# A change to a kernel

A Trainium2 kernel in raw Bass. Each change is traced through the code before it is run; then its result is given, and at the end why.

## The kernel

This version passes the check below. Parts that the changes do not touch are left out, as marked.

~~~python
import concourse.bass as bass
from concourse import mybir
from contextlib import ExitStack
# ... lines 4 to 9 stand in the diff
    N, D = x.shape
    E = src.shape[0]
    L, R = weights.shape[0], weights.shape[1]
    P = 128
    NW = -(-N // P)
    TAIL = N - (NW - 1) * P
    NPAD = NW * P
    KT = D // P
    EP = 125
    EC = E // EP
    assert EP * EC == E
    KH, H = 2, 4
    K = 7
    assert KH * (H - 1) < K <= KH * H
    NDE = E * K // NW
    NT = (E - NDE + NW * (P - 1)) // P
    NT += NT % 2
    DT = (NDE + NW * H * (P - 1)) // P
    DT += (NT + DT) % 2
    NTA = NT + DT
    NB = NW * (1 + H)
# ... lines 31 to 41 stand in the diff
    FEW = 4
    DA = 5
    NOWHERE = 2 * AW
    assert NOWHERE + AW <= 6 * 512
    done_at = [(j + 1) * NT // NW for j in range(NW)]
    NPS = 4
# ... lines 48 to 55 left out
    CW = 5
# ... lines 57 to 63 left out
    count_dram = nc.dram_tensor("count_blocks", (ND, P, AW), f32, kind="Internal").ap()
    ctx = ExitStack()
    with ctx:
        def sb(name, shape, dt=f32):
            return ctx.enter_context(nc.sbuf_tensor(name, shape, dt))
        def sem(name):
            return ctx.enter_context(nc.semaphore(name))
        ident = sb("ident", [P, P])
        ones = sb("ones", [P, P])
# ... lines 73 to 79 stand in the diff
        weight = sb("weight", [P, NT])
        win_i = sb("win_i", [1, NT], i32)
# ... lines 82 to 108 stand in the diff
        gamma_sb = sb("gamma_sb", [P, D])
        beta_sb = sb("beta_sb", [P, D])
        xt = sb("xt", [P, 3, D])
        hout = sb("hout", [P, CW, R * D])
        eps_col = sb("eps_col", [P, 1])
        wstats = sb("wstats", [P, 6])
        wmv = sb("wmv", [P, 2])
# ... lines 116 to 130 stand in the diff
        slots = [msg[:, k, :] for k in range(MSGS)] + [hout[:, CW - 1, k * D:(k + 1) * D]
                                                       for k in range(RING - MSGS)]
        y_win, e_win, x_win = (hout[:, 3, k * D:(k + 1) * D] for k in range(3))
        at = [0]
        def tmp(cols, dt=f32):
# ... lines 136 to 140 left out
        hits = (src_i.bitcast(f16)[:, 0:EC], src_i.bitcast(f16)[:, EC:2 * EC],
# ... lines 142 to 153 left out
        val_a, val_b = record[:, :, 0], record[:, :, 1]
        row = pos.bitcast(i32)
        d_lo, rel_win, pos_hi, pos_lo = tmp(EX), tmp(EX), tmp(EC), tmp(EX)
        rw_flat = tmp(SU * R * NW // 2, f16)
        s_hi, d_place = rw_flat[:, 0:EC], rw_flat[:, EC:2 * EC]
        rw_hot = rw_flat.rearrange("p (b s n) -> p b s n", b=2, s=SB)
        assert at[0] <= 12800
# ... lines 161 to 174 stand in the diff
        begun_ge = flat[0:ND, 2 * NTA + NT:2 * NTA + NT + DT]
        a_i, b_i, c_i, e_i = (msg[:, 4 * k:4 * k + 4, :].rearrange("p a b -> p (a b)")[:, 0:NTA]
                              .bitcast(i32) for k in range(4))
        pairs = [flat[:, k * (P * R + P * KH) // 2:(k + 1) * (P * R + P * KH) // 2].bitcast(f16)
# ... lines 179 to 183 left out
        def small(p, cols, dt=f32, slot=0):
# ... lines 185 to 194 left out
        ident16 = small(NB, NB // 2 + 1, f16)[:, 0:NB]
        ident512 = small(NB, NB // 2 + 1, f16)[:, 0:NB]
        one_col = small(EP, NB, f16)[:, 0:2 * NB - 1]
        tot_col = small(NB, 1)
# ... lines 199 to 204 stand in the diff
        n_tiles = small(P, NB, slot=2)
        d_size = small(P, ND, slot=2)
# ... lines 207 to 210 left out
        size_key = sb("size_key", [P, NW])
        place = sb("place", [P, NW])
        order = sb("order", [P, NW])
# ... lines 214 to 220 left out
        pair_a, pair_b = (msg[:, 4 * k:4 * k + 3, :].rearrange("p a b -> p (a b)")[:, 0:NW * NW]
# ... lines 222 to 228 left out
        psum = ctx.enter_context(nc.psum_tensor("psum", [P, 8 * 512], f32))
        banks = [psum[:, i * 512:(i + 1) * 512] for i in range(8)]
        assert 2 * AW <= 6 * 512 and EC // 2 <= 512
# ... lines 232 to 239 stand in the diff
        w0_ps = (banks[2], banks[3], banks[4])
        sa_ps, sb_ps, cnt_ps, misc_ps, inv_ps = banks[0:2], banks[2:4], banks[4], banks[5], banks[6]
# ... lines 242 to 250 left out
        s_tot = sem("s_tot")
        s_base = sem("s_base")
# ... lines 253 to 269 left out
        s_msg = [sem(f"s_msg{k}") for k in range(RING)]
        s_em = sem("s_em")
        s_mm = sem("s_mm")
        s_acc = sem("s_acc")
# ... lines 274 to 278 left out
        s_ab = sem("s_ab")
        s_sq = sem("s_sq")
# ... lines 281 to 287 stand in the diff
        s_xn = sem("s_xn")
        s_xc = sem("s_xc")
# ... lines 290 to 296 left out
        s_fin = sem("s_fin")
# ... lines 298 to 313 left out
        s_free = sem("s_free")
        s_weight = sem("s_weight")
# ... lines 316 to 322 stand in the diff
        s_out = sem("s_out")
        MM0 = BODY
        ACC0 = NPS
        BUF = 2
# ... lines 327 to 332 stand in the diff
        def window_at(eng, j):
            return nc.values_load_multi_w_load_instructions(
                order_i[0:1, bass.ds(j, 1)], engines=[eng], min_val=0, max_val=NW - 1,
                skip_runtime_bounds_check_because="a window's number is below NW")[1][0]
# ... lines 337 to 344 left out
        def apart(eng):
            eng.sem_inc(s_apart, 1)
        @block.sync
        def _(sp):
            for lst, at_ in ((src, src_i), (dst, dst_i), (etype, typ_i)):
                sp.dma_start(at_, lst.rearrange("(p t) -> p t", p=EP)).then_inc(s_edges, 16)
# ... lines 351 to 355 left out
            sp.dma_start(w0_sb[:, :, :], w0.rearrange("(k p) o -> p k o", p=P)).then_inc(s_w0, 16)
# ... lines 357 to 364 left out
            def load_root(l):
# ... lines 366 to 368 left out
                sp.dma_start(bias_sb[:, :], biases[bass.ds(l, 1), :]).then_inc(s_root, 16)
# ... lines 370 to 377 left out
            x1_view = x1_dram.rearrange("(w p) d -> w p d", p=P)
            h_views = [h.rearrange("(r w p) o -> w p r o", r=R, p=P) for h in h_tables]
            for b in range(2):
                sp.wait_ge(s_scat[b], EC // SU * (16 * SS))
            sp.wait_ge(s_sorted, 1)
            sp.dma_start(placed, placed_rows).then_inc(s_back, 16)
            with sp.Fori(0, NC) as c:
                for j in range(CW):
                    sp.wait_ge(s_h0, c * CW + (j + 1))
                    sp.dma_start(h0_view[bass.ds(c * CW + j, 1), :, :]
                                 .rearrange("w p o -> (w p) o"),
                                 hout[:, j, 0:D]).then_inc(s_hw[j], 16)
# ... lines 390 to 394 left out
            def load_cache(q):
                for i in range(K):
                    c = nc.values_load_multi_w_load_instructions(
                        top_i[0:1, i:i + 1], engines=[mybir.EngineType.SP], min_val=0,
                        max_val=NW - 1,
# ... lines 400 to 409 stand in the diff
            for b in range(ND):
# ... lines 411 to 417 stand in the diff
                    load_cache(q)
                    sp.wait_ge(s_hm, q * NW)
                    if q < L:
                        load_weights(q)
# ... lines 422 to 431 stand in the diff
                        sp.wait_ge(s_xn, j + 1)
                        sp.dma_start(x1_view[bass.ds(v, 1), :, :]
                                     .rearrange("w p d -> (w p) d"),
                                     x_win).then_inc(s_x1w, 16)
                    sp.wait_ge(s_half_out, j * 2 + 2 * (q * NW + 1))
                    sp.dma_start(h_views[(q + 1) % 2][bass.ds(v, 1), :, :, :]
                                 .rearrange("w p r o -> (w p) r o"),
                                 hout[:, 0, :].rearrange("p (r o) -> p r o", r=R)
                                 ).then_inc(s_hs, 16)
                def refill(used, j):
# ... lines 442 to 461 stand in the diff
                w0_, w1 = c * CW, min((c + 1) * CW, NW - 1)
# ... lines 463 to 467 left out
        def _(pool):
# ... lines 469 to 476 left out
            pool.memset(before[:, :], 1.0).then_inc(s_pool, 1)
# ... lines 478 to 485 left out
            pool.memset(flat[:, 0:2 * NTA], 0.0).then_inc(s_clear, 1)
# ... lines 487 to 498 left out
            def gather(q, table, rows):
# ... lines 500 to 505 left out
                for t in range(NT):
                    n = q * NT + t
                    if n >= RING:
                        pool.wait_ge(s_mm, MM0 + n + 1 - RING)
# ... lines 510 to 512 left out
                    ).then_inc(s_msg[n % RING], 16)
            pool.wait_ge(s_h0, NW)
            pool.memset(acc, 0.0).then_inc(s_acc, ACC0)
# ... lines 516 to 519 left out
        def _(pe):
            pe.wait_ge(s_const, 1)
            pe.sem_inc(s_hmm, BUF)
# ... lines 523 to 529 left out
            def multiply_window(w):
# ... lines 531 to 533 left out
                for k in range(KT):
                    mm = pe.matmul(w0_ps[s][:, 0:D], xt[:, s, k * P:(k + 1) * P],
                                   w0_sb[:, k, :], start=(k == 0), stop=(k == KT - 1))
                mm.then_inc(s_hmm, 1)
            def column_counts(w, n, first):
                k = first + w
                pe.wait_ge(s_hit, k + 1)
                for h in range(2):
                    mm = pe.matmul(col_ps[0:n, h, :], one_col[:, NB - 1 - w:NB - 1 - w + n],
                                   in_halves(hits[k % HITS])[:, h, :],
                                   start=(w == 0), stop=(w == n - 1))
                mm.then_inc(s_counted, 1)
# ... lines 546 to 554 stand in the diff
                    transpose_window(w + 1)
                multiply_window(w)
            def count_edges():
                for w in range(NW):
                    column_counts(w, NW, 0)
                pe.wait_ge(s_tot, 1)
                to_all_rows(NW, 256)
                pe.wait_ge(s_x, 32)
# ... lines 563 to 568 stand in the diff
                    column_counts(w, NB, NW)
                    if w % 10 == 9:
# ... lines 571 to 577 stand in the diff
                to = rank_ps[w % 2]
# ... lines 579 to 581 left out
                for h in range(2):
# ... lines 583 to 586 left out
                    mm = pe.matmul(to[0:EP, h, :], ident16[:, w:w + 1].to_broadcast([NB, EP]),
                                   in_halves(first_lo)[:, h, :], start=False, stop=True)
                mm.then_inc(s_counted, 1)
# ... lines 590 to 596 left out
            def window_product(q, n, h, k):
                if h == 0 and k == 0:
                    pe.wait_ge(s_xe, n + (ONE0 + 1))
                    pe.wait_ge(s_w, (q + 1) * (16 * KT))
                mm = pe.matmul(win_ps[h][:, :], xt[:, 0, k * P:(k + 1) * P],
                               w_sb[:, k, 2 * h:2 * h + 2, :].rearrange("p r o -> p (r o)"),
                               start=(k == 0), stop=(k == KT - 1))
                if k == KT - 1:
                    mm.then_inc(s_half, 1)
# ... lines 606 to 614 left out
            def window_work(q, work):
                first = 15 if q else 11
                for j in range(NW):
# ... lines 618 to 623 left out
                    for k in range(KT):
                        put(work, NT if j == NW - 2 else at0 + 7 + 2 * KT + k,
                            lambda n=n, k=k: window_root(q, n, k))
# ... lines 627 to 646 stand in the diff
                if q > 0:
                    pe.wait_ge(s_ev, q * NW + ONE0)
                work = {}
                if q < L:
# ... lines 651 to 654 left out
                for t in range(NT):
                    n = q * NT + t
                    run(work, t)
# ... lines 658 to 664 stand in the diff
                        run(work, late)
            pe.sem_inc(s_mm, MM0)
# ... lines 667 to 679 left out
            for ps, n in sums:
                mm = pe.matmul(ps[:, 0:n], zeros16[0:EP, 0:P], zeros16[0:EP, 0:n],
                               start=True, stop=False)
            mm.then_inc(s_sort_mm, SORT0)
# ... lines 684 to 697 left out
            for ps, n in sums:
                mm = pe.matmul(ps[:, 0:n], zeros16[0:EP, 0:P], zeros16[0:EP, 0:n],
                               start=False, stop=True)
            mm.then_inc(s_sorted, 1)
# ... lines 702 to 710 left out
            def build_counts():
# ... lines 712 to 714 left out
                for t in range(DT):
# ... lines 716 to 726 left out
                    if t:
                        pe.wait_ge(s_free, after & 127)
                        for c in range(KH):
                            mm = end_set(shut + c * R * P if c else shut)
# ... lines 731 to 741 left out
                for c in range(KH):
                    mm = end_set((ND - 1) % 2 * AW + c * R * P)
# ... lines 744 to 749 left out
        def _(act):
# ... lines 751 to 754 left out
            act.sem_inc(s_hs, 16)
            act.sem_inc(s_x1w, 16)
            act.sem_inc(s_hev, BUF)
            act.sem_inc(s_free, 2)
            def copy_transpose(c, j):
                act.wait_ge(s_tp, c * CW + (j + 1))
                act.wait_ge(s_hmm, c * CW + (BUF + j - 1))
                act.copy(xt[:, SLOT[j % CW], :], xt_ps[j % CW % 2][:, 0:D]).then_inc(s_xt, 1)
# ... lines 763 to 778 left out
            def window_exp(m):
                act.wait_ge(s_min, m + 1)
                act.activation(e_win, e_win, ACT.Exp).then_inc(s_exp, 1)
            def window_features(n, v):
                act.wait_ge(s_xn, n + 1)
                act.copy(cols(X, v * D, D), x_win).then_inc(s_xc, 1)
            def window_transposed(n):
                act.wait_ge(s_tw, n + 1)
                act.copy(xt[:, 0, :], win_t_ps[:, 0:D]).then_inc(s_xe, 1)
# ... lines 788 to 793 left out
            def window_root_out(n, v):
                act.wait_ge(s_hm, n + 1)
                act.copy(cols(acc, v * D, D), root_ps[:, 0:D]).then_inc(s_ev, 1)
            def final_sd(j):
                act.wait_ge(s_fin, j * NFIN + 4)
                act.activation(wsd[:, :], wmv[:, 1:2], ACT.Sqrt, bias=eps_col[:, :]
                               ).then_inc(s_fsd, 1)
            def flush_counts():
                for b in range(ND):
# ... lines 803 to 808 left out
                    else:
                        act.wait_ge(s_built, DT)
                    if b >= 2:
                        act.wait_ge(s_stored[b % 2], b // 2 * (16 * KH))
                    for k in range(KH):
                        bank = banks[b % 2 * KH + k]
                        c = act.copy(blocks[b % 2 * KH + k], bank)
                    c.then_inc(s_free, 1)
                for h in range(2):
# ... lines 818 to 831 stand in the diff
                    window_sd(n)
                    if j == NW - 1 and not last:
# ... lines 834 to 843 left out
            def serve_first():
# ... lines 845 to 860 left out
                for t0 in range(0, NT, HALF):
# ... lines 862 to 869 left out
                    for i, t in enumerate(tiles):
                        run(work, t)
                        if t >= BODY:
                            act.wait_ge(s_mm, MM0 + t + 1 - BODY)
# ... lines 874 to 924 left out
        def _(dve):
            steps = [0]
            def done(ins, more=0):
                steps[0] += 1
                ins.then_inc(s_dve, 1)
                dve.wait_ge(s_dve, more + steps[0])
# ... lines 931 to 952 left out
            by_window = (lambda a: a.rearrange("p (w v) -> p w v", v=1)
                         .to_broadcast([P, NW, NW]))
            over_windows = (lambda a: a.rearrange("p (w v) -> p w v", w=1)
# ... lines 956 to 959 left out
            def counted_columns(of, n, first):
# ... lines 961 to 965 left out
                dve.wait_ge(s_counted, first + n)
# ... lines 967 to 973 left out
            done(dve.tensor_scalar(ident512, ident16, float(LOW), None, ALU.mult))
            done(dve.memset(one_col, 0.0))
            done(dve.memset(one_col[:, NB - 1:NB], 1.0))
            counted_columns(s_hi, NW, 0)
# ... lines 978 to 996 stand in the diff
                                   accum_out=tot_d[0:EP, :]))
            dve.sem_inc(s_tot, 1)
            done(dve.tensor_scalar(hits[0], d_place, float(KH), 1.0, ALU.is_gt, ALU.add))
# ... lines 1000 to 1016 stand in the diff
                                   ALU.arith_shift_right))
# ... lines 1018 to 1125 left out
            def lane_part(b, t):
                dve.tensor_tensor(lane_hot[:, b, 0:SM, :], lanes(P, SM),
                                  spread(pos_lo, t, P, SM), ALU.is_equal).then_inc(s_lane, 1)
# ... lines 1129 to 1137 left out
            with dve.Fori(0, EC // SU) as i:
                for b in range(2):
                    t = i * SU + b * SB
                    for m in range(SM):
                        k, n = b * SB + m, b * SM + m
                        dve.wait_ge(s_sort_mm, i * SU + (SORT0 + k + 1 - SU))
                        dve.tensor_scalar(tile_hot[:, n, :], iota16[0:EP, :],
                                          pos_hi[:, bass.ds(t + m, 1)], None,
                                          ALU.is_equal).then_inc(s_hot, 1)
# ... lines 1147 to 1160 left out
            dve.scalar_tensor_tensor(dis[:, :], deg[:, :], 0.0, deg_s[:, :],
                                     ALU.is_gt, ALU.mult).then_inc(s_dis, 1)
# ... lines 1163 to 1170 left out
            def split_values(a, b, c, e):
                done(dve.tensor_scalar(c, b, 0, None, ALU.max))
                done(dve.tensor_scalar(c, c, 7, LOWBITS, ALU.bitwise_and,
                                       ALU.logical_shift_left))
                done(dve.tensor_scalar(e, a, 2, None, ALU.arith_shift_right))
                done(dve.tensor_tensor(c, e, c, ALU.bitwise_or))
# ... lines 1177 to 1194 stand in the diff
                a_s, b_s, c_s, e_s = (v[:, 0:NT] for v in (a_i, b_i, c_i, e_i))
                split_values(a_s, b_s, c_s, e_s)
# ... lines 1197 to 1203 left out
                dve.sem_inc(s_sparse, 1)
# ... lines 1205 to 1214 left out
            for t in range(DT):
# ... lines 1216 to 1219 left out
                dve.tensor_scalar(key_hot[t % OH], iota16[:, 0:R * P], d_key[:, t:t + 1], None,
                                  ALU.is_equal).then_inc(s_oh, 1)
# ... lines 1222 to 1234 left out
            def edge_matrix(q, t):
                n = q * NT + t
                dve.tensor_scalar(emat[:, n % BODY, :], iota[:, 0:P], node[:, t:t + 1],
                                  weight[:, t:t + 1], ALU.is_equal, ALU.mult).then_inc(s_em, 1)
            def add_tiles(q, work):
                for t in range(NT):
# ... lines 1241 to 1247 left out
                    dve.wait_ge(s_acc, ACC0 + n)
                    if q == 0:
                        if t not in early:
                            edge_weights(t, w)
                    elif t + HALF < NT:
# ... lines 1253 to 1259 stand in the diff
                    if at > NT:
                        work[at]()
            def first_work(n, v):
                def after(i):
                    dve.wait_ge(s_first, n * NFIRST + i)
                def scaled():
                    dve.wait_ge(s_acc, ACC0 + done_at[n])
# ... lines 1267 to 1285 left out
            def window_work(q, j, v):
# ... lines 1287 to 1294 left out
                def partial():
                    dve.wait_ge(s_acc, ACC0 + q * NT + done_at[j])
# ... lines 1297 to 1313 left out
                def negative():
                    after(4)
                    dve.tensor_scalar(e_win, y_win, 0.0, None, ALU.min).then_inc(s_min, 1)
# ... lines 1317 to 1329 left out
                def own(i):
                    dve.wait_ge(s_fin, j * NFIN + i)
                def sum_of_layers():
                    after(5)
# ... lines 1334 to 1341 stand in the diff
                    dve.bn_stats(var_in, x_win).then_inc(s_fin, 1)
                    own(3)
                    apart(dve)
                    dve.bn_aggr(wmv[:, :], var_in).then_inc(s_fin, 1)
                def final_inverse():
                    dve.wait_ge(s_fsd, j + 1)
                    dve.reciprocal(wrstd[:, :], wsd[:, :]).then_inc(s_fin, 1)
# ... lines 1349 to 1355 left out
            def dense_added(q, j):
                n, v = q * NW + j, window_at(mybir.EngineType.DVE, j)
                a = cols(acc, v * D, D)
                dve.wait_ge(s_used, (n + 1) * K)
                dve.wait_ge(s_acc, ACC0 + q * NT + done_at[j] - DA)
# ... lines 1361 to 1374 stand in the diff
                    v = window_at(mybir.EngineType.DVE, j)
# ... lines 1376 to 1381 stand in the diff
                    for i in after:
                        steps[done_at[j] + i] = ((lambda j=j: begun(j)) if i == 0 else
# ... lines 1384 to 1395 left out
def kernel(**inputs):
# ... lines 1397 to 1409 left out
    rows = -(-n // 128) * 128
    out = nc.dram_tensor("out_0_dram", (n, d), f32, kind="ExternalOutput").ap()
    h0_table = nc.dram_tensor("h0_table", (rows, d), f32, kind="Internal").ap()
    h_tables = [nc.dram_tensor(f"h_table{i}", (r * rows, d), f32, kind="Internal").ap()
                for i in range(2)]
    inv_dram = nc.dram_tensor("inv_dram", (r * rows // 128, 128), f32, kind="Internal").ap()
    x1_dram = nc.dram_tensor("x1_dram", (rows, d), f32, kind="Internal").ap()
# ... lines 1417 to 1421 left out
~~~

## The check

Each version is built for the chip and then run in the instruction-level simulator with its race detector on. The run must end, and the outputs must be finite and agree with the reference within bounds. A version can fail by a data race, a semaphore race, a deadlock, NaN or inf, wrong values, a read of memory that it has not written, or a refusal by the build. The simulator fills memory that was never written with NaN and refuses most reads of bytes that still belong to an earlier tile. The race detector takes semaphore waits and drains, with what follows from them, as order. Queue order serves between TensorE's matmuls and transposes, except in the row-tile case below; on another engine it does not order a compute instruction's write after an earlier compute instruction's read, whatever the distance. It also counts as data races, when nothing orders them, two engines on one PSUM bank and 32-partition quadrant, reads included; two matmuls from different row tiles of one tiling mode into one bank and quadrant; and two Pool instructions in which different Q7 cores both read or both write the same 16 partitions, the cores being counted from each operand's start partition. A wait on an engine's compute instruction covers its earlier compute instructions. Most reads of SBUF or PSUM bytes last written under another tensor's name are refused, padding included.

## Change 1, to the kernel above

~~~diff
--- before.py
+++ after.py
@@ -4,6 +4,7 @@
 def build_program(nc, x, src, dst, etype, w0, weights, roots, biases, gammas, betas, out,
                   h0_table, h_tables, inv_dram, x1_dram, placed_dram):
     f32, f16, i32 = mybir.dt.float32, mybir.dt.float16, mybir.dt.int32
+    f32r = mybir.dt.float32r
     ALU = mybir.AluOpType
     ACT = mybir.ActivationFunctionType
     AXX = mybir.AxisListType.X
@@ -31,11 +32,13 @@
     ND = NW * H
     HALF = 8
     BODY = 2 * HALF
+    MOST = 1 << 14
+    CAP = MOST - EC
+    HI_MASK = -(1 << 11)
     MSGS = 16
     RING = MSGS + 4
     WINS = 8
     AW = KH * R * P
-    AF = 4
     OH = 4
     HITS = 4
     FB = 22
@@ -73,7 +76,6 @@
         before = sb("before", [EP, EP])
         iota = sb("iota", [P, R * P])
         iota16 = sb("iota16", [P, NTA], f16)
-        g_src = sb("g_src", [P, NT], i32)
         g_rel = sb("g_rel", [P, NT], i32)
         node = sb("node", [P, NT])
         key = sb("key", [P, NT])
@@ -82,27 +84,36 @@
         order_i = sb("order_i", [1, NW], i32)
         dis = sb("dis", [P, NW])
         X = sb("X", [P, NW * D])
-        arena = sb("arena", [P, 12800 + 6400])
-        X1 = arena[:, NW * D:2 * NW * D]
-        KA = NW * D // (R * D)
-        hcache = arena[:, 0:KA * R * D].rearrange("p (c r d) -> p c r d", c=KA, r=R)
-        acc = arena[:, 12800:12800 + NW * D]
+        acc = sb("acc", [P, NW * D])[:, :]
+        early_only = ExitStack()
+        def first(name, shape, dt=f32):
+            return early_only.enter_context(nc.sbuf_tensor(name, shape, dt))
+        arena = first("arena", [P, 12800])
         inv_b = arena[:, 0:R * NPAD]
+        w0_sb = first("w0_sb", [P, KT, D])
+        d_key = first("d_key", [P, DT])
+        d_slot = first("d_slot", [P, DT])
+        neg_node = first("neg_node", [P, NT])
+        g_src = first("g_src", [P, NT], i32)
+        early_only.close()
+        cache = sb("cache", [P, K, R, 2, D], f32r)
+        assert K * R * 2 * D <= 12800 + KT * D + 2 * DT + 2 * NT
+        rest = 12800 + KT * D + 2 * DT + 2 * NT - K * R * 2 * D + 64
+        sb("rest", [P, rest])
         msg = sb("msg", [P, MSGS, D])
         idx = sb("idx", [P, 2 * SS], i32)
         EM = 32
-        emat = sb("emat", [P, EM, P])
-        more_blocks = sb("more_blocks", [P, K - AF, R * P])
-        blocks = ([emat[:, BODY + k * R:BODY + (k + 1) * R, :].rearrange("p r d -> p (r d)")
-                   for k in range(AF)] + [more_blocks[:, k, :] for k in range(K - AF)])
-        assert BODY + AF * R <= EM
+        build = first("build", [P, EM, P])
+        early_only.close()
+        emat = sb("emat", [P, BODY, P])
+        counts = sb("counts", [P, K, R * P], f32r)
+        assert BODY * P + K * R * P >= EM * P
+        blocks = [counts[:, k, :] for k in range(K)]
+        raw_blocks = [b.bitcast(f32) for b in blocks]
         found = sb("found", [P, R, P], f16)
         zeros16 = sb("zeros16", [P, R * P], f16)
-        d_key = sb("d_key", [P, DT])
-        d_slot = sb("d_slot", [P, DT])
         end_i = sb("end_i", [1, ND], i32)
         top_i = sb("top_i", [1, K], i32)
-        w0_sb = sb("w0_sb", [P, KT, D])
         w_sb = sb("w_sb", [P, KT, R, D])
         root_sb = sb("root_sb", [P, KT, D])
         bias_sb = sb("bias_sb", [1, D])
@@ -116,15 +127,14 @@
         wsd = sb("wsd", [P, 1])
         wrstd = sb("wrstd", [P, 1])
         wnmr = sb("wnmr", [P, 1])
-        neg_node = sb("neg_node", [P, NT])
         square = hout[:, 1, :]
         assert HALF * P == R * D
         hcache0 = ([hout[:, 2, k * D:(k + 1) * D] for k in range(R)] +
                    [w0_sb[:, k, :] for k in range(KT)])
         hcache0 = hcache0 + [hout[:, 3, 3 * D:4 * D]]
-        h_late = hout[:, 1, :].rearrange("p (r d) -> p r d", r=R)
-        hcaches = [hcache[:, c, :, :] for c in range(KA)] + [h_late]
-        assert K <= len(hcache0) and K <= len(hcaches)
+        masked = hout[:, 1, :].rearrange("p (r d) -> p r d", r=R)
+        x1_slots = [hout[:, 2, k * D:(k + 1) * D] for k in range(2)]
+        assert K <= len(hcache0)
         turns = (hout[0:1, 1, D:R * D].bitcast(i32), hout[0:1, 3, D:R * D].bitcast(i32))
         TURNS = (R - 1) * D // 4
         assert DT <= 2 * TURNS and TURNS % FEW == 0
@@ -161,14 +171,14 @@
         tile_hot = (arena[0:EP, 0:SR * NTA // 2].bitcast(f16)
                     .rearrange("p (s n) -> p s n", s=SR))
         assert SR * NTA // 2 <= 5 * EC + EC // 2 + EC
-        cells = emat[0:EP, :, :].rearrange("p a b -> p (a b)").bitcast(f16)
+        cells = build[0:EP, :, :].rearrange("p a b -> p (a b)").bitcast(f16)
         batch = SB * P
         lane_hot, node_hot = (cells[:, k * 2 * batch:(k + 1) * 2 * batch]
                               .rearrange("p (b s n) -> p b s n", b=2, s=SB) for k in range(2))
         slot_a, slot_b = (cells[:, 4 * batch + k * SR * P:4 * batch + (k + 1) * SR * P]
                           .rearrange("p (s n) -> p s n", s=SR) for k in range(2))
         assert 4 * batch + 2 * SR * P <= 2 * EM * P
-        flat = emat[:, :, :].rearrange("p a b -> p (a b)")
+        flat = build[:, :, :].rearrange("p a b -> p (a b)")
         placed = flat[:, 0:2 * NTA].rearrange("p (t v) -> p t v", v=2)
         assert 2 * NTA + NT + DT <= EM * P
         win_ge = flat[0:NW, 2 * NTA:2 * NTA + NT]
@@ -199,6 +209,13 @@
         start_col = small(NB, 1)
         tot_pick = small(NB, NB)
         tot_d = sb("tot_d", [P, 1])
+        row_n = sb("row_n", [P, K])
+        row_first = sb("row_first", [P, K])
+        row_ok = sb("row_ok", [P, K])
+        part_of = sb("part_of", [P, K])
+        taken = sb("taken", [P, NW])
+        best = sb("best", [P, 1])
+        chosen = sb("chosen", [P, NW])
         d_first = sb("d_first", [P, 1])
         top = sb("top", [P, NW])
         n_tiles_i = small(P, NB, i32, slot=2)
@@ -232,8 +249,8 @@
         col_ps = psum[:, 6 * 512:8 * 512].rearrange("p (h c) -> p h c", h=2)[:, :, 0:EC // 2]
         rank_ps = [psum[:, s * 1024:(s + 1) * 1024].rearrange("p (h c) -> p h c", h=2)
                    [:, :, 0:EC // 2] for s in range(2)]
-        dense_ps = banks[4:6]
-        agg_ps = banks[0:NPS]
+        dense_ps = banks[2:6]
+        agg_ps = [banks[k // 2][:, k % 2 * D:(k % 2 + 1) * D] for k in range(NPS)]
         xt_ps = banks[0:2]
         even_ps, odd_ps = banks[6], banks[7]
         win_t_ps, root_ps, win_ps = even_ps, odd_ps, (odd_ps, even_ps)
@@ -281,7 +298,7 @@
         s_first = sem("s_first")
         s_nmr = sem("s_nmr")
         s_x1w = sem("s_x1w")
-        s_x1 = sem("s_x1")
+        s_x1 = [sem(f"s_x1_{k}") for k in range(2)]
         s_step = sem("s_step")
         s_var = sem("s_var")
         s_wsd = sem("s_wsd")
@@ -316,7 +333,11 @@
         s_stored = [sem(f"s_stored{h}") for h in range(2)]
         s_counts = [sem(f"s_counts{c}") for c in range(K)]
         s_used = sem("s_used")
-        s_hc = sem("s_hc")
+        s_first_cache = sem("s_first_cache")
+        s_hc = [sem(f"s_hc{c}") for c in range(K)]
+        s_masked = sem("s_masked")
+        s_high = sem("s_high")
+        s_split = sem("s_split")
         s_dstep = sem("s_dstep")
         s_dense = sem("s_dense")
         s_outn = sem("s_outn")
@@ -327,6 +348,7 @@
         SORT0 = SU
         ONE0 = 1
         NFIRST, NSTEP, NFIN = 3, 5, 5
+        SPLIT0, SPLITS = 3, 2
         block = ctx.enter_context(nc.Block())
         def cols(tensor, start, n):
             return tensor[:, bass.ds(start, n)]
@@ -400,10 +422,11 @@
                         skip_runtime_bounds_check_because="a chunk's number is below NW")[1][0]
                     if q == 0:
                         sp.dma_start(hcache0[i], h0_view[bass.ds(c, 1), :, :]
-                                     .rearrange("w p o -> (w p) o")).then_inc(s_hc, 16)
+                                     .rearrange("w p o -> (w p) o")).then_inc(s_first_cache, 16)
                     else:
-                        sp.dma_start(hcaches[i], h_views[q % 2][bass.ds(c, 1), :, :, :]
-                                     .rearrange("w p r o -> (w p) r o")).then_inc(s_hc, 16)
+                        sp.dma_start(cache[:, i, :, 1, :].bitcast(f32),
+                                     h_views[q % 2][bass.ds(c, 1), :, :, :]
+                                     .rearrange("w p r o -> (w p) r o")).then_inc(s_hc[i], 16)
             for j in range(CW):
                 sp.wait_ge(s_hw[j], 16 * NC)
             load_cache(0)
@@ -411,7 +434,7 @@
                 sp.wait_ge(s_free, b + 3)
                 for k in range(KH):
                     sp.dma_start(count_dram[b, :, k * R * P:(k + 1) * R * P],
-                                 blocks[b % 2 * KH + k]).then_inc(s_stored[b % 2], 16)
+                                 raw_blocks[b % 2 * KH + k]).then_inc(s_stored[b % 2], 16)
             for q in range(L + 1):
                 if q > 0:
                     sp.wait_ge(s_hs, (q * NW + ONE0) * 16)
@@ -422,10 +445,8 @@
                         load_root(q)
                     if q > 1:
                         load_affine(q - 1)
-                if q == 1:
+                if q == L:
                     sp.wait_ge(s_x1w, (NW + ONE0) * 16)
-                    sp.dma_start(X1.rearrange("p (w d) -> p w d", w=NW),
-                                 x1_dram.rearrange("(w p) d -> p w d", p=P)).then_inc(s_x1, 16)
                 def store(j):
                     v = window_at(mybir.EngineType.SP, j)
                     if q == 0:
@@ -442,20 +463,31 @@
                     for c in range(K):
                         h, k = divmod(c, KH)
                         sp.wait_ge(s_used, used * K + (q * NW * K + c + 1))
-                        sp.dma_start(blocks[c].rearrange("p (o k) -> p o k", o=1),
+                        sp.dma_start(raw_blocks[c].rearrange("p (o k) -> p o k", o=1),
                                      count_dram[bass.ds(j * H + h, 1), :,
                                                 k * R * P:(k + 1) * R * P]
                                      .rearrange("o p k -> p o k")
                                      ).then_inc(s_counts[c], 16)
+                def fetch_x1(j):
+                    v = window_at(mybir.EngineType.SP, j)
+                    if j >= 2:
+                        sp.wait_ge(s_fin, (j - 2) * NFIN + 2)
+                    sp.dma_start(x1_slots[j % 2], x1_view[bass.ds(v, 1), :, :]
+                                 .rearrange("w p d -> (w p) d")).then_inc(s_x1[j % 2], 16)
                 refill(0, 1)
-                with sp.Fori(1, NW - 1) as j:
-                    refill(j, j + 1)
-                    if q < L:
+                if q < L:
+                    with sp.Fori(1, NW - 1) as j:
+                        refill(j, j + 1)
                         store(j - 1)
-                if q < L:
                     refill(NW - 1, 0)
                     store(NW - 2)
                     store(NW - 1)
+                else:
+                    fetch_x1(0)
+                    for j in range(1, NW - 1):
+                        refill(j, j + 1)
+                        fetch_x1(j)
+                    fetch_x1(NW - 1)
             ov = acc.rearrange("p (w d) -> p w d", w=NW)
             sp.wait_ge(s_outn, NW)
             for c in range(NC):
@@ -546,9 +578,13 @@
             def to_all_rows(n, at):
                 pe.matmul(misc_ps[:, at:at + n], ones[0:n, :], tot_pick[0:n, 0:n],
                           start=True, stop=True).then_inc(s_base, 1)
+            def row_sums():
+                pe.wait_ge(s_tot, 2)
+                pe.matmul(misc_ps[0:EP, 0:K], before[:, :], row_n[0:EP, :],
+                          start=True, stop=True).then_inc(s_base, 1)
             def dense_sums():
-                pe.wait_ge(s_tot, 2)
-                pe.matmul(misc_ps[0:EP, 0:1], before[:, :], tot_d[0:EP, :],
+                pe.wait_ge(s_tot, 3)
+                pe.matmul(misc_ps[0:EP, K:K + 1], before[:, :], tot_d[0:EP, :],
                           start=True, stop=True).then_inc(s_base, 1)
             def first_product(w):
                 if w + 1 < NW:
@@ -563,6 +599,8 @@
                 pe.wait_ge(s_w0, 16)
                 transpose_window(0)
                 for w in range(NW // 2):
+                    if w == NW // 4:
+                        row_sums()
                     first_product(w)
                 dense_sums()
                 for w in range(NB):
@@ -571,7 +609,7 @@
                         first_product(NW // 2 + w // 10)
                 for w in range(NW // 2 + NB // 10, NW):
                     first_product(w)
-                pe.wait_ge(s_tot, 3)
+                pe.wait_ge(s_tot, 4)
                 to_all_rows(NB, 128)
             def rank(w):
                 k = NW + NB + w
@@ -627,20 +665,22 @@
             def dense_product(q, j, i):
                 n, (c, r) = q * NW + j, divmod(i, R)
                 if i == 0:
-                    pe.wait_ge(s_hc, (q + 1) * (16 * K))
+                    if q == 0:
+                        pe.wait_ge(s_first_cache, 16 * K)
                     if n:
                         pe.wait_ge(s_dense, n)
                 if r == 0:
                     pe.wait_ge(s_counts[c], (n + 1) * 16)
+                    if q and j == 0:
+                        pe.wait_ge(s_split, (q - 1) * K + c + 1)
                 if q:
-                    to, first = dense_ps[r // 2][:, r % 2 * D:(r % 2 + 1) * D], r % 2 == 0
-                    last = r % 2 == 1
-                    rows = hcaches[c][:, r, :]
+                    mm = pe.matmul(dense_ps[r], blocks[c][:, r * P:(r + 1) * P],
+                                   cache[:, c, r, :, :].rearrange("p s d -> p (s d)"),
+                                   start=(c == 0), stop=(c == K - 1))
                 else:
-                    to, first, rows = dense_ps[0][:, 0:D], r == 0, hcache0[c]
-                    last = r == R - 1
-                mm = pe.matmul(to, blocks[c][:, r * P:(r + 1) * P], rows,
-                               start=(c == 0 and first), stop=(c == K - 1 and last))
+                    mm = pe.matmul(dense_ps[0][:, 0:D], raw_blocks[c][:, r * P:(r + 1) * P],
+                                   hcache0[c], start=(c == 0 and r == 0),
+                                   stop=(c == K - 1 and r == R - 1))
                 if r == R - 1:
                     mm.then_inc(s_used, 1)
             def aggregate(q):
@@ -658,7 +698,7 @@
                     pe.wait_ge(s_em, n + 1)
                     pe.wait_ge(s_msg[n % RING], (n // RING + 1) * 16)
                     pe.wait_ge(s_acc, ACC0 + n + 1 - NPS)
-                    pe.matmul(agg_ps[n % NPS][:, 0:D], emat[:, n % BODY, :], slots[n % RING],
+                    pe.matmul(agg_ps[n % NPS], emat[:, n % BODY, :], slots[n % RING],
                               start=True, stop=True).then_inc(s_mm, 1)
                 for late in sorted(work):
                     if late >= NT:
@@ -818,14 +858,19 @@
                     act.wait_ge(s_stored[h], (ND + 1 - h) // 2 * (16 * KH))
                 for c in range(K):
                     h, k = divmod(c, KH)
-                    act.dma_start(blocks[c], count_dram[h, :, k * R * P:(k + 1) * R * P]
+                    act.dma_start(raw_blocks[c], count_dram[h, :, k * R * P:(k + 1) * R * P]
                                   ).then_inc(s_counts[c], 16)
             def window_out(n, v):
                 for h in range(2):
                     window_half_out(n, h)
                 window_root_out(n, v)
+            def high_parts(q):
+                for c in range(K):
+                    act.wait_ge(s_masked, (q - 1) * K + c + 1)
+                    act.copy(cache[:, c, :, 0, :], masked).then_inc(s_high, 1)
             def serve_messages(q, last=False):
                 u = None
+                high_parts(q)
                 for j in range(NW):
                     n = q * NW + j
                     v = window_at(mybir.EngineType.Activation, j)
@@ -978,19 +1023,38 @@
             dve.sem_inc(s_tot, 1)
             done(dve.memset(pos, 0.0))
             done(dve.memset(d_place, 0.0))
+            done(dve.memset(taken[:, :], 0.0))
             dve.wait_ge(s_base, 1)
-            done(dve.scalar_tensor_tensor(size_key[:, :], misc_ps[:, 256:256 + NW], 32.0,
-                                          iota[:, 0:NW], ALU.mult, ALU.add))
-            done(dve.tensor_tensor(pair_a, over_windows(size_key[:, :]),
-                                   by_window(size_key[:, :]), ALU.is_gt))
-            done(dve.tensor_reduce(place[:, :], pair_a, AXX, ALU.add))
-            done(dve.tensor_tensor(pair_a, over_windows(place[:, :]), by_window(iota[:, 0:NW]),
-                                   ALU.is_equal))
-            done(dve.tensor_tensor(pair_b, pair_a, over_windows(iota[:, 0:NW]), ALU.mult))
-            done(dve.tensor_reduce(top[:, :], pair_b, AXX, ALU.add))
+            for i in range(K):
+                done(dve.scalar_tensor_tensor(place[:, :], taken[:, :], float(-CAP),
+                                              misc_ps[:, 256:256 + NW], ALU.mult, ALU.add))
+                done(dve.tensor_scalar(place[:, :], place[:, :], 0.0, float(CAP),
+                                       ALU.max, ALU.min))
+                done(dve.scalar_tensor_tensor(size_key[:, :], place[:, :], 32.0, iota[:, 0:NW],
+                                              ALU.mult, ALU.add))
+                done(dve.tensor_reduce(best[:, :], size_key[:, :], AXX, ALU.max))
+                dve.scalar_tensor_tensor(chosen[:, :], size_key[:, :], best[:, :], iota[:, 0:NW],
+                                         ALU.is_equal, ALU.mult, accum_out=top[:, i:i + 1])
+                done(dve.scalar_tensor_tensor(order[:, :], size_key[:, :], best[:, :],
+                                              taken[:, :], ALU.is_equal, ALU.mult,
+                                              accum_out=part_of[:, i:i + 1]))
+                done(dve.scalar_tensor_tensor(taken[:, :], size_key[:, :], best[:, :],
+                                              taken[:, :], ALU.is_equal, ALU.add))
             done(dve.tensor_copy(top_i[:, :], top[0:1, 0:K]))
             for i in range(K):
-                done(dve.tensor_scalar(hits[2], s_hi, top[0:EP, i:i + 1], float(i + 1),
+                done(dve.tensor_scalar(hits[2], s_hi, top[0:EP, i:i + 1], 0.0,
+                                       ALU.is_equal, ALU.add, accum_out=row_n[0:EP, i:i + 1]))
+            dve.sem_inc(s_tot, 1)
+            dve.wait_ge(s_base, 2)
+            done(dve.scalar_tensor_tensor(row_first[0:EP, :], part_of[0:EP, :], float(-CAP),
+                                          misc_ps[0:EP, 0:K], ALU.mult, ALU.add))
+            done(dve.tensor_scalar(row_ok[0:EP, :], row_first[0:EP, :], 0.0, None, ALU.is_ge))
+            done(dve.scalar_tensor_tensor(row_ok[0:EP, :], row_first[0:EP, :], float(CAP),
+                                          row_ok[0:EP, :], ALU.is_lt, ALU.mult))
+            done(dve.tensor_tensor(row_ok[0:EP, :], row_ok[0:EP, :], iota[0:EP, 1:K + 1],
+                                   ALU.mult))
+            for i in range(K):
+                done(dve.tensor_scalar(hits[2], s_hi, top[0:EP, i:i + 1], row_ok[0:EP, i:i + 1],
                                        ALU.is_equal, ALU.mult))
                 done(dve.tensor_tensor(d_place, d_place, hits[2], ALU.add))
             done(dve.tensor_scalar(hits[2], d_place, 0.0, None, ALU.is_gt, ALU.add,
@@ -1000,17 +1064,22 @@
             for h in range(2, H):
                 done(dve.tensor_scalar(hits[1], d_place, float(h * KH), None, ALU.is_gt))
                 done(dve.tensor_tensor(hits[0], hits[0], hits[1], ALU.add))
-            dve.wait_ge(s_base, 2)
-            done(dve.tensor_copy(d_first[0:EP, :], misc_ps[0:EP, 0:1]))
+            dve.wait_ge(s_base, 3)
+            done(dve.tensor_copy(d_first[0:EP, :], misc_ps[0:EP, K:K + 1]))
             done(dve.tensor_tensor_scan(runs[2], one_row, hits[2], d_first[0:EP, :],
                                         ALU.mult, ALU.add))
             done(dve.scalar_tensor_tensor(hits[2], runs[2], float(NDE), hits[2],
                                           ALU.is_le, ALU.mult))
+            done(dve.scalar_tensor_tensor(hits[1], hits[0], float(-KH), d_place,
+                                          ALU.mult, ALU.add))
+            done(dve.scalar_tensor_tensor(hits[1], hits[1], float(KH - 1), hits[2],
+                                          ALU.add, ALU.mult))
+            dve.scalar_tensor_tensor(val_b, hits[1], float(P * 8), val_b, ALU.mult, ALU.add)
             done(dve.tensor_tensor(hits[0], hits[0], hits[2], ALU.mult))
             done(dve.scalar_tensor_tensor(d_hi, hits[0], float(NW), d_hi, ALU.mult, ALU.add))
             counted_columns(d_hi, NB, NW)
             dve.sem_inc(s_tot, 1)
-            dve.wait_ge(s_base, 3)
+            dve.wait_ge(s_base, 4)
             done(dve.tensor_scalar(n_tiles_i[:, :], misc_ps[:, 128:128 + NB], float(P - 1), None,
                                    ALU.add))
             done(dve.tensor_scalar(n_tiles_i[:, :], n_tiles_i[:, :], 7, None,
@@ -1177,18 +1246,12 @@
                 done(dve.tensor_scalar(b, b, 3, None, ALU.arith_shift_right))
                 done(dve.tensor_scalar(a, a, 3, None, ALU.bitwise_and))
             a_d, b_d, c_d, e_d = (v[:, NT:NTA] for v in (a_i, b_i, c_i, e_i))
-            split_values(a_d, b_d, c_d, e_d)
+            done(dve.tensor_scalar(c_d, a_d, 2, P - 1, ALU.arith_shift_right, ALU.bitwise_and))
+            done(dve.tensor_scalar(e_d, b_d, 10, None, ALU.arith_shift_right))
+            dve.scalar_tensor_tensor(d_slot[:, :], e_d, float(P), c_d, ALU.mult, ALU.add)
+            done(dve.tensor_scalar(b_d, b_d, 3, P - 1, ALU.arith_shift_right, ALU.bitwise_and))
+            done(dve.tensor_scalar(a_d, a_d, R - 1, None, ALU.bitwise_and))
             done(dve.scalar_tensor_tensor(d_key[:, :], a_d, float(P), b_d, ALU.mult, ALU.add))
-            done(dve.tensor_scalar(e_d, c_d, P - 1, None, ALU.bitwise_and))
-            done(dve.tensor_copy(d_slot[:, :], e_d))
-            done(dve.tensor_scalar(c_d, c_d, 7, None, ALU.arith_shift_right))
-            chunk, part = e_d.bitcast(f32), a_d.bitcast(f32)
-            done(dve.tensor_copy(chunk, c_d))
-            for i in range(K):
-                if i % KH:
-                    done(dve.tensor_scalar(part, chunk, top[:, i:i + 1], float(i % KH * P),
-                                           ALU.is_equal, ALU.mult))
-                    done(dve.tensor_tensor(d_slot[:, :], d_slot[:, :], part, ALU.add))
             dve.sem_inc(s_decoded, 1)
             dve.wait_ge(s_decoded, 1)
             def sparse_edges():
@@ -1253,7 +1316,7 @@
                         edge_matrix(q, t + HALF)
                     dve.wait_ge(s_mm, MM0 + n + 1)
                     a = cols(acc, w * D, D)
-                    dve.tensor_tensor(a, a, agg_ps[n % NPS][:, 0:D], ALU.add).then_inc(s_acc, 1)
+                    dve.tensor_tensor(a, a, agg_ps[n % NPS], ALU.add).then_inc(s_acc, 1)
                     if t + 1 in work:
                         work[t + 1]()
                 for at in sorted(work):
@@ -1334,8 +1397,8 @@
                     dve.scalar_tensor_tensor(e_win, y_win, -1.0, x_old, ALU.add, ALU.add
                                              ).then_inc(s_fin, 1)
                     own(1)
-                    dve.wait_ge(s_x1, 16)
-                    dve.tensor_tensor(x_win, e_win, cols(X1, v * D, D), ALU.add
+                    dve.wait_ge(s_x1[j % 2], (j // 2 + 1) * 16)
+                    dve.tensor_tensor(x_win, e_win, x1_slots[j % 2], ALU.add
                                       ).then_inc(s_fin, 1)
                 def final_variance():
                     own(2)
@@ -1361,14 +1424,25 @@
                 if q == 0:
                     dve.tensor_tensor(a, a, dense_ps[0][:, 0:D], ALU.add).then_inc(s_dense, 1)
                 else:
-                    for r in range(R):
-                        if r:
-                            dve.wait_ge(s_dstep, (n - NW) * (R - 1) + r)
+                    for i in range(2 * R):
+                        r, part = divmod(i, 2)
+                        if i:
+                            dve.wait_ge(s_dstep, (n - NW) * (2 * R - 1) + i)
                         s = dve.scalar_tensor_tensor(
-                            a, dense_ps[r // 2][:, r % 2 * D:(r % 2 + 1) * D],
+                            a, dense_ps[r][:, part * D:(part + 1) * D],
                             cols(inv, v + r * NW, 1), a, ALU.mult, ALU.add)
-                        s.then_inc(s_dstep if r < R - 1 else s_dense, 1)
+                        s.then_inc(s_dstep if i < 2 * R - 1 else s_dense, 1)
                 dve.wait_ge(s_dense, n + 1)
+            def cache_mask(q, c):
+                dve.wait_ge(s_hc[c], q * 16)
+                dve.wait_ge(s_high, (q - 1) * K + c)
+                dve.tensor_scalar(masked.bitcast(i32), cache[:, c, :, 1, :].bitcast(i32),
+                                  HI_MASK, None, ALU.bitwise_and).then_inc(s_masked, 1)
+            def cache_rest(q, c):
+                dve.wait_ge(s_high, (q - 1) * K + c + 1)
+                dve.tensor_tensor(cache[:, c, :, 1, :], cache[:, c, :, 1, :].bitcast(f32),
+                                  cache[:, c, :, 0, :].bitcast(f32), ALU.subtract
+                                  ).then_inc(s_split, 1)
             def window_steps(q):
                 parts = {}
                 def begun(j):
@@ -1376,6 +1450,11 @@
                     parts[j] = window_work(q, j, v) if q else first_work(j, v)
                     parts[j][0]()
                 steps = {}
+                if q:
+                    for c in range(K):
+                        steps[SPLIT0 + c * SPLITS] = lambda c=c: cache_mask(q, c)
+                        steps[SPLIT0 + 1 + c * SPLITS] = lambda c=c: cache_rest(q, c)
+                assert SPLIT0 + K * SPLITS <= done_at[0] - DA
                 after = sorted(window_work(q, 0, 0) if q else first_work(0, 0))
                 for j in range(NW):
                     steps[done_at[j] - DA] = lambda j=j: dense_added(q, j)
~~~

### Trace

1. The diff, hunk by hunk.
- Names: `f32r`, `MOST`, `CAP`, `HI_MASK`; `AF` goes.
- SBUF: `acc` becomes its own tensor; `arena`, `w0_sb`, `d_key`, `d_slot`, `neg_node`, `g_src` go into a scope that closes, and `cache` plus `rest` take the space. `build` likewise gives way to `emat` and `counts`.
- Aliases: `masked` on `hout[:, 1]`, `x1_slots` on `hout[:, 2]`; `X1`, `hcaches`, `h_late` go. `cells` and `flat` move to `build`.
- Small tensors `row_n` to `chosen`.
- PSUM: `dense_ps = banks[2:6]`; `agg_ps` becomes four half-banks of banks 0 and 1.
- Semaphores: `s_x1` and `s_hc` become lists; `s_first_cache`, `s_masked`, `s_high`, `s_split` are new.
- SP: cache loads, raw blocks, `fetch_x1` in place of one X1 load.
- PE: `row_sums`, renumbered `s_tot`, float32r dense products, the new `agg_ps` operand.
- ACT: `high_parts`.
- DVE: choice of chunks, row cap, decoding, `agg_ps` operand, X1 slots, eight dense additions, cache split steps.

2. Sizes. `arena` 12800 held X1 as its second half of `NW * D`, and `HALF * P == R * D` gives R * D = 1024. With `inv_b` of `R * NPAD` columns in 12800, NW = 25, R = 4, D = 256 and KT = 2 fit. E is set in the inputs, not printed; EC = 800 would give NT = 588, DT = 318, `done_at[0]` = 23.

3. SBUF overlay. Early tensors: 12800 + 512 + 636 + 1176 = 15124 words. `cache` = 7*4*2*256 = 14336, `rest` = 852, together 15188, so `msg` starts past the early ones. `emat` 2048 + `counts` 3584 cover `build` at 4096. Growth over the old layout is about 150 words.

4. Do late reads see bytes of an early name after `cache` is written? The first write to `cache` is `load_cache(1)`, behind `sp.wait_ge(s_hs, (q * NW + ONE0) * 16)`, i.e. all stores of pass 0. Dense products of pass 0 reading `w0_sb` precede those stores through `s_used` and `dense_added`. The uses of `neg_node` and `g_src` stand in omitted lines; nothing printed reads them after pass 0. Closed as far as printed.

5. The cache split, q = 1, c = 0. SP's DMA fills part 1, `s_hc[0]` = 16. DVE masks into `masked`, `s_masked` = 1; ACT copies to part 0, `s_high` = 1; DVE subtracts in place, waiting `s_high` >= 1. The mask for c = 1 waits `s_high` >= 1, so `masked` is not overwritten early. The in-place write follows the mask's read through DVE to ACT and back. For q = 2 the values are 32, 8 and 8. The mask leaves 12 stored mantissa bits and the rest is a short remainder. Closed by `dve.wait_ge(s_high, (q - 1) * K + c + 1)`.

6. Deadlock? PE's `dense_product` for j = 0 waits `s_split` >= c + 1. DVE's step 4 + 2c runs after tile 3 + 2c, so the products of chunk c must be placed no earlier than PE slot 4 + 2c. The placement lines (651 to 654) are left out, so the question stays open. The assertion 3 + 14 <= 23 - 5 holds with these sizes. ACT blocking in `high_parts` waits only for DVE steps 3 to 15, which need no printed ACT work of that pass.

7. Counting phase. `row_sums` waits `s_tot` 2, `dense_sums` 3, the last `to_all_rows` 4; DVE increments after the column sums, `row_n`, `tot_d` and the second counts, and waits `s_base` 1, 2, 3, 4 in the same sequence. All write `misc_ps`, each after DVE finished its previous reads with `done`. `size_key` stays below 2^14 * 32 + 32, exact in fp32. The `top` accumulator is followed by a waited instruction. Closed.

8. Dense PSUM in q >= 1. `dense_ps[r]` is bank 2 + r, 512 columns: one full bank each, with `start=(c == 0)`. DVE reads after `s_used` (n + 1) * K and PE writes window n + 1 only after `s_dense` >= n + 1. Closed. Pass 0 uses bank 2 under the same waits.

9. Aggregation PSUM. `agg_ps = [banks[k // 2][:, k % 2 * D:(k % 2 + 1) * D] for k in range(NPS)]`: tile 0 takes bank 0 columns 0 to 255, tile 1 bank 0 columns 256 to 511, tiles 2 and 3 bank 1. Previously each tile in flight had its own bank. Can PE write one half while DVE reads the other?
PE, tile n: waits `s_em` n + 1, the message, and `pe.wait_ge(s_acc, ACC0 + n + 1 - NPS)`. For n = 1 this is 4 + 1 + 1 - 4 = 2, already met by the initial increment of 4. DVE, tile 0: `dve.wait_ge(s_mm, MM0 + n + 1)` asks for tile 0's matmul only, then the add reads `agg_ps[0]` in bank 0. Tile 1's matmul writes bank 0 on all 128 partitions with nothing between it and that read.

10. Could another wait order them? For the pair to be ordered, PE's tile n + 1 would need DVE's add of tile n, i.e. `s_acc` >= ACC0 + n + 1, or DVE would need `s_mm` >= MM0 + n + 2. PE has ACC0 + n + 2 - 4 = ACC0 + n - 2, the adds up to tile n - 3. In a middle trip, n = 100: PE's tile 101 needs adds through tile 97, while DVE's add of 100 needs matmul 100. `s_em` for tile 101 comes in later passes from the edge matrix issued at t = 93, ahead of the add of tile 100. The message ring is 20 deep and adds no wait on this add. The last pair, 586 and 587, is alike. An even tile's read is therefore almost always open against the odd tile's write.

11. Do disjoint columns excuse it? The Trainium skill's PSUM page says a TensorE write and a VectorE access to the same bank and quadrant collide even at disjoint columns, and the check counts this as a data race. Both sides span partitions 0 to 127. Nothing closes this one.

12. X1 slots. `fetch_x1(j)` waits `s_fin` (j - 2) * 5 + 2, the sum for window j - 2, and DVE waits `s_x1[j % 2]` (j // 2 + 1) * 16; one transfer in flight per semaphore. Closed.

13. Weighing. The bank sharing of step 9 is unordered on every schedule, in every pass from the first aggregated tiles, and comes before any use of `cache` in q = 1. The placement in step 6 is a lesser open risk and would come later. float32r operands are declared float32r at their ACT and DVE writers and bitcast for the DMAs, so no refusal by the build is evident. The forecast is a data race: PE writing one half of an aggregation bank while DVE reads the other.

Verdict before the run: it fails with a data race (chance of passing: 5 in 100).

### Result

The version failed with a data race.

~~~text
PsumBankConflict: PSUM bank conflict (core 0): DVE READ(psum) and the earlier PE WRITE(psum) both use PSUM bank 0, partitions 0-31, and nothing orders them: the earlier instruction is PE instruction #5882 and engine DVE is only synchronized with PE instructions through #5881.
Prior Instruction I-31165 :  PE Matmult wait:S[s_acc]>=2 out=[dt.float32@psum_set+256:[[4096, 128], [1, 256]]] in=[dt.float32@msg_set+256:[[4096, 128], [1, 256]], dt.float32@emat_set+128:[[2048, 128], [1, 128]]] start_tensor_calc=True stop_tensor_calc=True tile_size=(128, 128) tile_position=(0, 0)  update:S[s_mm]++1
Current Instruction I-59873 : DVE TensorTensor out=[dt.float32@acc_set:R[DVE_tmp_59878][[6400, 128], [1, 256]]] in=[dt.float32@acc_set:R[DVE_tmp_59878][[6400, 128], [1, 256]], dt.float32@psum_set:[[4096, 128], [1, 256]]] op=AluOpType.add  update:S[s_acc]++1
~~~

## Trying a fix

Steps 9 and 10 found this fault. PE instruction #5882 waits `S[s_acc]>=2` and writes `psum_set+256`, tile 1's half of bank 0. DVE's add reads the other half at offset 0 and is synchronized only through #5881, the matmul before. Distinct banks for tiles in flight are needed.

~~~diff
--- before.py
+++ after.py
@@ -48,5 +48,5 @@
     assert NOWHERE + AW <= 6 * 512
     done_at = [(j + 1) * NT // NW for j in range(NW)]
-    NPS = 4
+    NPS = 2
     SB = 8
     SU = 2 * SB
@@ -251,5 +251,5 @@
                    [:, :, 0:EC // 2] for s in range(2)]
         dense_ps = banks[2:6]
-        agg_ps = [banks[k // 2][:, k % 2 * D:(k % 2 + 1) * D] for k in range(NPS)]
+        agg_ps = [banks[k][:, 0:D] for k in range(NPS)]
         xt_ps = banks[0:2]
         even_ps, odd_ps = banks[6], banks[7]
~~~

Tile n + 1 now lies in the other bank, and tile n + 2, which shares tile n's bank, waits for `ACC0 + n + 1`, the add of tile n. Banks 2 to 5 stay with the dense products. The new risk is a deadlock: PE runs two tiles ahead of DVE instead of four, while the placement of the dense products before `dense_added` is not printed. A fault hidden later, in the cache split or its aliases, is also possible. Chance of passing: 62 in 100.

The patched version passed the check.

The pass confirms that one bank per tile, with PE waiting for the add of tile n before tile n + 2 writes that bank, removes the race; the patched version was not run on a chip. It cures the fault and keeps the float32r products and eight dense additions. It gives up overlap: PE may run two tiles ahead instead of four, in pass 0 too. The feared deadlock did not occur. No printed line shows another place to mend.

## Why change 1 failed

The rule is the check's: two engines on one PSUM bank and 32-partition quadrant need an order, even at disjoint columns. Before the change `agg_ps = banks[0:NPS]` gave each of the four tiles in flight its own bank, so the wait on `s_acc` that protects a slot protected its bank as well.

A chip could be harmed too (not run): the Trainium skill's PSUM page reports `PSUM_COLLISION` and mostly wrong data for overlapping TensorE writes and VectorE reads at disjoint columns.

The trace in hindsight. The forecast was right. Steps 9 to 11 decided it: the wait value 2 for tile 1, the shared bank 0, and the disjoint columns that do not excuse it.

One clause of step 6 does not hold: DVE's steps 3 to 15 do need printed ACT work of that pass, since `cache_mask` from c = 1 and `cache_rest` wait for `s_high`, which `high_parts` raises. ACT's copies come in the order of `c`, so no deadlock follows from it.

Step 2's EC = 800 is an assumption, since E is not printed; NT = 588, DT = 318 and 23 follow from it. Steps 4 and 6 rested on left-out lines, and so did the "always" of step 10 for pass 0, since that step follows `s_em` in later passes only. The patched version keeps the overlay and the cache split with its `s_split` waits, and the check raises neither a stale read nor a deadlock there; the failing run itself does not settle them. The second doubt, in step 6, is therefore not a fault that the check finds in the patched version.

To carry over. When a change packs two rotating matmul outputs into halves of one PSUM bank, check that the reader of one half is ordered against the TensorE write of the other; a wait for its own tile's matmul is not enough.
